# A change to a kernel

A Trainium2 kernel in raw Bass. Each change is traced through the code before it is run; then its result is given, and at the end why.

## The inputs

From the reference program:

~~~python
kernel_name = 'mk_lm_tower_d2_tok_ids512_r4_0f3d0c'
~~~

The reference program's inputs, by name, type and shape:

~~~text
x: int32 [4, 512]
L0_tok_emb_table: float32 [16, 89]
L0_tok_proj_w: float32 [528, 39]
L0_tok_proj_b: float32 [39]
L0_attn_W_q: float32 [8, 128, 64]
L0_attn_W_k: float32 [8, 128, 64]
L0_attn_W_v: float32 [8, 128, 64]
L0_attn_W_o: float32 [8, 64, 128]
L0_ffn_router_w: float32 [128, 4]
L0_ffn_router_b: float32 [4]
L0_ffn_enc_w1: float32 [4, 128, 256]
L0_ffn_enc_b1: float32 [4, 256]
L0_ffn_enc_w2: float32 [4, 256, 256]
L0_ffn_enc_b2: float32 [4, 256]
L0_ffn_enc_g: float32 [4, 256]
L0_ffn_enc_beta: float32 [4, 256]
L0_ffn_attn_in_w: float32 [4, 256, 768]
L0_ffn_attn_in_b: float32 [4, 768]
L0_ffn_attn_out_w: float32 [4, 256, 256]
L0_ffn_attn_out_b: float32 [4, 256]
L0_ffn_lstm_wi_f: float32 [4, 256, 1024]
L0_ffn_lstm_wh_f: float32 [4, 256, 1024]
L0_ffn_lstm_b_f: float32 [4, 1024]
L0_ffn_lstm_wi_b: float32 [4, 256, 1024]
L0_ffn_lstm_wh_b: float32 [4, 256, 1024]
L0_ffn_lstm_b_b: float32 [4, 1024]
L0_ffn_sig_w1: float32 [4, 512, 256]
L0_ffn_sig_b1: float32 [4, 256]
L0_ffn_sig_w2: float32 [4, 256, 256]
L0_ffn_sig_b2: float32 [4, 256]
L0_ffn_tan_w1: float32 [4, 512, 256]
L0_ffn_tan_b1: float32 [4, 256]
L0_ffn_tan_w2: float32 [4, 256, 256]
L0_ffn_tan_b2: float32 [4, 256]
L0_ffn_dec_w1: float32 [4, 256, 256]
L0_ffn_dec_b1: float32 [4, 256]
L0_ffn_dec_w2: float32 [4, 256, 128]
L0_ffn_dec_b2: float32 [4, 128]
L0_ffn_dec_g: float32 [4, 128]
L0_ffn_dec_beta: float32 [4, 128]
L1_attn_A_log: float32 [64]
L1_attn_B_mat: float32 [64, 128]
L1_attn_C_mat: float32 [128, 64]
L1_attn_D_vec: float32 [128]
L1_attn_dt_w: float32 [1, 128]
L1_attn_dt_b: float32 [1]
L1_attn_gamma: float32 [128]
L1_attn_beta: float32 [128]
L1_ffn_W1: float32 [128, 128]
L1_ffn_b1: float32 [128]
L1_ffn_W2: float32 [128, 128]
L1_ffn_b2: float32 [128]
~~~

## The kernel

This version passes the check below. Parts that the changes do not touch are left out, as marked.

~~~python
import concourse.bass as bass
from concourse import mybir
# ... lines 3 to 8 stand in the diff
ACT = mybir.ActivationFunctionType
AX = mybir.AxisListType
P = 128
B, S, D = 4, 512, 128
TOK = B * S
TILES = TOK // P
BT = S // P
EPS = 1e-5
VOCAB, D_EMB = 16, 89
# ... lines 18 to 21 left out
BF = B * N_FRAMES
AH, ADK = 8, 64
E, DM, NH, DH = 4, 256, 16, 16
KH = DM // P
G4 = 4 * DM
NST = 64
def columns(*widths):
    at, out = 0, {}
# ... lines 30 to 34 left out
ATT, ATT_W = columns(("aow", KH * DM), ("wi", 2 * KH * G4))
# ... lines 36 to 38 left out
BLOCKS = G4 // P
# ... lines 40 to 60 left out
class Core:
    def __init__(self, nc, ctx):
        self.nc, self.ctx = nc, ctx
        self.bank = [ctx.enter_context(nc.psum_tensor(f"bank{i}", [P, 512], F32)) for i in range(8)]
# ... lines 65 to 69 left out
    def sb(self, ctx, name, shape, dt=F32):
        return ctx.enter_context(self.nc.sbuf_tensor(name, shape, dt))
    def sems(self, tag, names):
        made = [self.stage.enter_context(self.nc.semaphore(f"{tag}_{n}")) for n in names.split()]
        self.made += made
        return made
    def run(self, stage, d):
        self.made = []
# ... lines 78 to 80 left out
def embed(core, d):
    nc = core.nc
    half = BF // 2 * VOCAB
    with ExitStack() as ctx:
# ... lines 85 to 102 left out
        loaded, zeroed, placed, cast, hot, dft_done, squared, summed, mag_ready, enc_done, enc_ready, h_done, h_kept = \
# ... lines 104 to 214 left out
def causal_attention(core, d):
    nc, bank = core.nc, core.bank
    PAIRS_IN = AH // 2
# ... lines 218 to 222 left out
    with ExitStack() as ctx:
# ... lines 224 to 230 left out
        pT = core.sb(ctx, "apT", [P, 2, 5, S])
        negmax = core.sb(ctx, "anegmax", [P, 2, BT, 2])
# ... lines 233 to 253 left out
        with nc.Block() as block:
# ... lines 255 to 420 left out
            def _(act):
# ... lines 422 to 425 left out
                def exponent(u):
                    pair, qt = divmod(u, BT)
                    for head in range(2):
                        act.wait_ge(maxed, 2 * u + head + 1)
                        if pair >= 2 and head == 0:
                            act.wait_ge(turned, 5 * (pair - 1))
                        nc.scalar.activation(p[:, pair % 2, head, qt, 0:width(qt)],
                                             bank[SCORE_BANKS[u % 2][head]][:, 0:width(qt)], ACT.Exp,
                                             bias=negmax[:, pair % 2, qt, head:head + 1],
                                             accum_out=total[:, pair % 2, qt, head:head + 1]).then_inc(exped, 1)
# ... lines 436 to 441 left out
                def keep_values(pair):
                    b, n = divmod(pair, PAIRS_IN)
                    act.wait_ge(valued, pair + 1)
                    nc.scalar.activation(qT[:, n, b * S:(b + 1) * S], bank[6][:], ACT.Copy).then_inc(out_kept, 1)
# ... lines 446 to 463 left out
def router(core, d):
    nc = core.nc
    with ExitStack() as ctx:
# ... lines 467 to 474 left out
        loaded, logits_mm, step, shifted_ready, ex_ready = core.sems("ro", "loaded mm step shifted ex")
        with nc.Block() as block:
# ... lines 477 to 488 left out
            def _(dve):
# ... lines 490 to 493 left out
                nc.vector.tensor_tensor(logit[:], core.bank[0][:, 0:TILES * E].rearrange("p (t e) -> p t e", e=E),
                                        rb[:].unsqueeze(1).broadcast_to([P, TILES, E]), ALU.add).then_inc(step, 1)
                dve.wait_ge(step, 1)
                nc.vector.tensor_reduce(top[:], logit[:], AX.X, ALU.max).then_inc(step, 1)
                dve.wait_ge(step, 2)
                nc.vector.tensor_tensor(shifted[:], logit[:], wide(top[:]), ALU.subtract).then_inc(shifted_ready, 1)
                dve.wait_ge(ex_ready, 1)
                nc.vector.tensor_reduce(total[:], ex[:], AX.X, ALU.add).then_inc(step, 1)
# ... lines 502 to 506 left out
            def _(act):
                act.wait_ge(shifted_ready, 1)
                nc.scalar.activation(ex[:], shifted[:], ACT.Exp).then_inc(ex_ready, 1)
def experts_encode(core, d):
    nc, bank = core.nc, core.bank
    with ExitStack() as ctx:
        steps = E * B
        w = core.sb(ctx, "ew", [P, 2, ENC_W])
        cols = core.sb(ctx, "ecols", [P, 2, COLS_W])
        rows = core.sb(ctx, "erows", [P, 2, 2, 2, DM])
        qbs = core.sb(ctx, "eqbs", [P, 2, KH])
        h1 = core.sb(ctx, "eh1", [P, 2, KH, S])
        h2 = core.sb(ctx, "eh2", [P, 2, BT, DM])
# ... lines 520 to 527 stand in the diff
        var = core.sb(ctx, "evar", [P, BT])
        std = core.sb(ctx, "estd", [P, BT])
        rstd = core.sb(ctx, "erstd", [P, BT])
        (qbs_done, h1_mm, h1_kept, h2_mm, h2_kept, stats_done, mv_done, var_done, std_done, rstd_done, normed,
         hn_turned, hT_kept, qk_mm, q_kept, k_kept, v_mm, v_kept) = core.sems(
# ... lines 533 to 539 stand in the diff
            width = {"ew1": DM, "ew2": DM, "qkv": 3 * DM}[name]
            at = ENC[name] + part * width + lo
            return w[:, s // B % 2, at:at + n]
        def col(s, name, part):
            return cols[:, s // B % 2, COLS[name] + part:COLS[name] + part + 1]
# ... lines 545 to 548 left out
        with nc.Block() as block:
            @block.sync
            def _(sp):
                def load_expert(e):
                    half = e % 2
                    for lo, hi, signal in ((0, ENC["ew2"], ew1_in), (ENC["ew2"], ENC["qkv"], ew2_in),
                                           (ENC["qkv"], ENC_W, qkv_in)):
                        sp.dma_start(w[:, half, lo:hi], d["w_encode"][e, :, lo:hi]).then_inc(signal[half], 16)
                        if lo == 0:
                            sp.dma_start(cols[:, half], d["cols"][e]).then_inc(vectors_in[half], 16)
                            for n, name in enumerate(("eb2", "vb")):
                                for twice in range(2):
# ... lines 561 to 589 stand in the diff
                def encode1(b):
# ... lines 591 to 619 left out
                def project(b, side):
# ... lines 621 to 654 left out
            def _(dve):
                def norm(b):
                    if b % B == 0:
                        half = b // B % 2
                        dve.wait_ge(vectors_in[half], 5 * 16 * (b // B // 2 + 1))
                        nc.vector.tensor_scalar(qbs[:, half], cols[:, half, COLS["qb"]:COLS["qb"] + KH],
                                                float(DH) ** -0.5, None, ALU.mult).then_inc(qbs_done, 1)
                    for pair in range(2):
                        dve.wait_ge(h2_mm, 2 * b + pair + 1)
                        nc.vector.tensor_tensor(h2[:, b % 2, 2 * pair:2 * pair + 2],
                                                bank[2 + pair][:].rearrange("p (t n) -> p t n", t=2), rows[:, b // B % 2, 0],
# ... lines 666 to 676 left out
                    dve.wait_ge(rstd_done, b + 1)
# ... lines 678 to 708 stand in the diff
                        dve.wait_ge(v_mm, 2 * b + pair + 1)
                        nc.vector.tensor_tensor(
                            vx[:, b % 2, 2 * pair:2 * pair + 2, :, 0:DH].rearrange("p t h r -> p (t h) r"),
# ... lines 712 to 720 stand in the diff
                    if b % B == 0:
# ... lines 722 to 725 left out
                                             ).then_inc(h1_kept, 1)
# ... lines 727 to 742 stand in the diff
                    if b < steps - 1:
                        relu(b + 1)
                    act.wait_ge(hn_turned, b + 1)
# ... lines 746 to 754 stand in the diff
                        act.wait_ge(qbs_done, b // B + 1)
# ... lines 756 to 768 stand in the diff
    nc, bank = core.nc, core.bank
    core.lstm = core.ctx.enter_context(ExitStack())
    core.wh = core.sb(core.lstm, "wh", [P, 2 * E * KH * G4])
    (wh_in,) = core.sems("ba", "whin")
# ... lines 773 to 785 stand in the diff
        on = core.xn[:, 0:BT * NH * DH // D].rearrange("p t d -> p (t d)").rearrange(
            "p (t h r) -> p t h r", t=BT, h=NH)
# ... lines 788 to 819 stand in the diff
            return bank[(2, 3, 4, 7)[n] if slab == SLABS - 1 else 7]
        def project_bank(slab, n):
            return bank[(4, 7)[n] if slab == SLABS - 1 else 7]
# ... lines 823 to 834 stand in the diff
                def load_out_weights(e):
                    sp.dma_start(w[:, 0:ATT["wi"]], d["w_attend"][e, :, 0:ATT["wi"]]).then_inc(out_w_in, 16)
                def load_in_weights(e, way):
                    lo, hi = (ATT["wi"] + (way + n) * KH * G4 for n in range(2))
                    sp.dma_start(w[:, lo:hi], d["w_attend"][e, :, lo:hi]).then_inc(wi_in[way], 16)
                def load_columns(e):
                    sp.dma_start(cols[:], d["cols"][e]).then_inc(cols_in, 16)
                def store_products(slab, way):
# ... lines 843 to 919 stand in the diff
                                                pT[:, h % RING, kt], start=kt == 0, stop=kt == BT - 1)
                    last.then_inc(valued, 1)
                def turn_values(slab, qt):
                    if qt == 0:
                        pe.wait_ge(o_kept, 4 * (slab + 1))
                        if slab > 0:
                            pe.wait_ge(z_kept, NH * slab)
                    elif slab < SLABS - 1:
                        pe.wait_ge(on_done, BT * slab + qt)
                    for g in range(4):
                        last = nc.tensor.transpose(turn_bank(slab, qt)[:, g * P:(g + 1) * P],
                                                   o[:, g, qt * P:(qt + 1) * P], core.ident[:])
                    last.then_inc(o_turned, 1)
                def turn_divided(slab, k):
                    pe.wait_ge(on_done, BT * (slab + 1))
                    if k > 0 and slab < SLABS - 1:
                        pe.wait_ge(oT_kept, KH * slab + k)
                    for qt in range(BT):
                        last = nc.tensor.transpose(turn_bank(slab, k)[:, qt * P:(qt + 1) * P],
                                                   on[:, qt, k * NH // KH:(k + 1) * NH // KH].rearrange("p h r -> p (h r)"),
                                                   core.ident[:])
                    last.then_inc(on_turned, 1)
                def project(slab, m):
# ... lines 943 to 952 left out
                    last.then_inc(a_mm, 1)
                def product(slab, n, k):
                    way, block = divmod(n, BLOCKS)
                    if k == 0:
                        held = len(LATE_BANKS) if slab == SLABS - 1 else 1
                        if n == 0:
                            pe.wait_ge(a_kept, KH * (slab + 1))
                        elif n >= held:
# ... lines 961 to 964 left out
                    last = nc.tensor.matmul(product_bank(slab, n)[:], w[:, at:at + P], aT[:, k], start=k == 0,
# ... lines 966 to 1013 stand in the diff
                    turn_divided(SLABS - 1, k)
                for m in range(KH):
                    project(SLABS - 1, m)
                for n in range(NH):
                    for k in range(KH):
                        product(SLABS - 1, n, k)
# ... lines 1020 to 1030 stand in the diff
                    if qt == 0 and slab > 0:
                        dve.wait_ge(on_turned, KH * slab)
                        dve.wait_ge(on_done, BT * slab)
                    nc.vector.reciprocal(inv[:, qt], heads[:, :, DH]).then_inc(inverted, 1)
                    dve.wait_ge(inverted, BT * slab + qt + 1)
                    nc.vector.tensor_tensor(on[:, qt], heads[:, :, 0:DH],
                                            inv[:, qt].unsqueeze(2).broadcast_to([P, NH, DH]), ALU.mult).then_inc(on_done, 1)
                def keep_product(slab, n):
                    way, block = divmod(n, BLOCKS)
                    dve.wait_ge(z_mm, NH * slab + n + 1)
                    if n == 0 and slab % B == 0:
                        dve.wait_ge(cols_in, 16 * (slab // B + 1))
                    if block == 0 and slab > 0:
                        dve.wait_ge(z_stored[way], 16 * slab)
# ... lines 1045 to 1073 stand in the diff
                    divide(SLABS - 1, qt)
                for n in range(NH):
                    keep_product(SLABS - 1, n)
# ... lines 1077 to 1085 stand in the diff
                    pool.wait_ge(part1, j + 1)
                    if j > 0:
                        pool.wait_ge(part3, j)
                    nc.gpsimd.tensor_tensor(rest[:], negated, parts[0], ALU.subtract).then_inc(rested, 1)
                    pool.wait_ge(rested, j + 1)
# ... lines 1091 to 1110 stand in the diff
                        act.wait_ge(o_turned, g)
                    nc.scalar.activation(o[:, g % 4], bank[6][:], ACT.Copy).then_inc(o_kept, 1)
                def keep_divided(slab, k):
                    act.wait_ge(on_turned, KH * slab + k + 1)
                    if k == 0 and slab > 0:
                        act.wait_ge(a_mm, KH * slab)
                    nc.scalar.activation(oT[:, k], turn_bank(slab, k)[:], ACT.Copy).then_inc(oT_kept, 1)
                def keep_projected(slab, m):
                    act.wait_ge(a_mm, KH * slab + m + 1)
                    if m == 0 and slab > 0:
                        act.wait_ge(z_mm, NH * slab)
                    if m == 0 and slab % B == 0:
# ... lines 1123 to 1147 stand in the diff
                for m in range(KH):
                    keep_projected(SLABS - 1, m)
CHAINS = ((0, 0), (1, 0), (0, 1), (1, 1))
PARTS = 3
QUARTERS = 4
# ... lines 1153 to 1156 left out
HS_STEPS = 32
TURN = 2 * HS_STEPS
def recurrence(core, d):
    nc, bank = core.nc, core.bank
    chains = len(CHAINS)
    pairs = E // 2
    with ExitStack() as ctx:
        region = core.wh
        parts = core.sb(ctx, "lparts", [P, 2, pairs, KH, PARTS, 2, QUARTERS, 256], BF16)
# ... lines 1166 to 1170 left out
        half = core.sb(ctx, "lhalf", [P, chains, 2, BLOCKS, ROWS_OF_8])
# ... lines 1172 to 1188 left out
        def four(name):
            return core.sems("ls", " ".join(f"{name}{x}" for x in range(chains)))
        (made, turned, paired, summed, gated, multiplied, celled, tanhed, stated, rest1, ready, placed) = (
            four(n) for n in ("made", "turned", "paired", "summed", "gated", "multiplied", "celled", "tanhed", "stated", "rest1",
                              "ready", "placed"))
        zx_in = [core.sems("ls", "zxin00 zxin01"), core.sems("ls", "zxin10 zxin11")]
        hs_out = [core.sems("ls", "hsout00 hsout01"), core.sems("ls", "hsout10 hsout11")]
        part1, rested, part2, part3 = core.sems("ls", "part1 rested part2 part3")
        def load_zx(sp, way, c, buf):
            first = c * ZX_STEPS if way == 0 else c * -ZX_STEPS + (S - ZX_STEPS)
# ... lines 1199 to 1201 left out
        def store_hs(sp, way, c, buf):
            first = c * HS_STEPS if way == 0 else c * -HS_STEPS + (S - HS_STEPS)
# ... lines 1204 to 1206 left out
        def piece(i):
            return region[:, i * 2048:(i + 1) * 2048]
        def part(i, n):
# ... lines 1210 to 1253 left out
        with nc.Block() as block:
# ... lines 1255 to 1271 left out
            def _(dve):
# ... lines 1273 to 1276 left out
                def sum_pairs(x, t):
                    dve.wait_ge(placed[x], t + 1)
                    dve.wait_ge(turned[x], t + 1)
                    rows = tz[:, x].rearrange("p (n m r) -> p m n r", n=BLOCKS, r=ROWS_OF_8)
# ... lines 1281 to 1384 left out
def experts_after(core, d):
    nc, bank = core.nc, core.bank
    STEPS = E * B
    Y_BANK = 2
    HALVES = B // 2
    IN, OWN, OUT = range(3)
    TURN_BANKS = {IN: (4, 5, 3, 4), OUT: (7, 6, 0, 1)}
    DT_BANKS, U_BANKS = (6, 0), (7, 1)
    STATE_BANKS = (5, 2, 3, 4)
# ... lines 1394 to 1396 left out
        rows = core.sb(ctx, "crows", [P, 2, 3 * D])
# ... lines 1398 to 1903 left out
def pack(x, **w):
# ... lines 1905 to 1912 left out
    def rows(a):
# ... lines 1914 to 1957 left out
    wh = n.stack([permute_gates(spread(ff["lstm_wh_" + c])) for c in "fb"])
    wh = wh.reshape(2, E // 2, 2, KH, P, BLOCKS, 4, 32)
# ... lines 1960 to 1973 left out
def build(nc, d):
# ... lines 1975 to 1981 stand in the diff
            core.run(phase, d)
# ... lines 1983 to 2005 left out
~~~

## The check

Each version is built for the chip and then run in the instruction-level simulator with its race detector on. The run must end, and the outputs must be finite and agree with the reference within bounds. A version can fail by a data race, a semaphore race, a deadlock, NaN or inf, wrong values, a read of memory that it has not written, or a refusal by the build. The simulator fills memory that was never written with NaN and refuses most reads of bytes that still belong to an earlier tile. The race detector takes semaphore waits and drains, with what follows from them, as order. Queue order serves between TensorE's matmuls and transposes, except in the row-tile case below; on another engine it does not order a compute instruction's write after an earlier compute instruction's read, whatever the distance. It also counts as data races, when nothing orders them, two engines on one PSUM bank and 32-partition quadrant, reads included; two matmuls from different row tiles of one tiling mode into one bank and quadrant; and two Pool instructions in which different Q7 cores both read or both write the same 16 partitions, the cores being counted from each operand's start partition. A wait on an engine's compute instruction covers its earlier compute instructions. Most reads of SBUF or PSUM bytes last written under another tensor's name are refused, padding included.

## Change 1, to the kernel above

~~~diff
--- before.py
+++ after.py
@@ -3,6 +3,7 @@
 from contextlib import ExitStack
 import numpy as np
 F32 = mybir.dt.float32
+F32R = mybir.dt.float32r
 BF16 = mybir.dt.bfloat16
 I32 = mybir.dt.int32
 ALU = mybir.AluOpType
@@ -520,8 +521,8 @@
         hn = core.sb(ctx, "ehn", [P, 2, BT, DM])
         hT = core.sb(ctx, "ehT", [P, 2, KH, S])
         qk = core.sb(ctx, "eqk", [P, 2, KH, S])
-        rest = core.sb(ctx, "erest", [P, 2, KH, S])
-        parts = core.sb(ctx, "eparts", [P, 2, 2, 3, KH, S], BF16)
+        high = core.sb(ctx, "ehigh", [P, 2, 2, KH, S], F32R)
+        low = core.sb(ctx, "elow", [P, 2, 2, KH, S])
         vx = core.sb(ctx, "evx", [P, 2, BT, NH, DH + 1])
         stats = core.sb(ctx, "estats", [P, BT, 6])
         mv = core.sb(ctx, "emv", [P, BT, 2])
@@ -533,7 +534,7 @@
             "ee", "qbs h1mm h1kept h2mm h2kept stats mv var std rstd normed hnturned hTkept qkmm qkept kkept "
                   "vmm vkept")
         ew1_in, ew2_in, qkv_in, vectors_in = (core.sems("ee", f"{n}0 {n}1") for n in ("ew1", "ew2", "qkv", "vec"))
-        part1, part2, part3, rested = (core.sems("ee", f"{n}q {n}k") for n in ("p1", "p2", "p3", "rest"))
+        high_done, low_done = (core.sems("ee", f"{n}q {n}k") for n in ("high", "low"))
         qk_out = [core.sems("ee", "qout0 qout1"), core.sems("ee", "kout0 kout1")]
         vx_out = core.sems("ee", "vout0 vout1")
         def weight(s, name, part, lo, n):
@@ -561,29 +562,29 @@
                                     sp.dma_start(rows[:, half, n, twice], d["rows"][e, ROWS[name]:ROWS[name] + DM]
                                                  .partition_broadcast(P)).then_inc(vectors_in[half], 16)
                 def store_part(b, side, part):
-                    sp.wait_ge((part1, part2, part3)[part][side], b + 1)
-                    sp.dma_start(d["qk"][b, side, part].rearrange("(c p) n -> p c n", p=P),
-                                 parts[:, b % 2, side, part]).then_inc(qk_out[side][b % 2], 16)
-                def store_later_parts(b):
+                    sp.wait_ge((high_done, low_done)[part][side], b + 1)
+                    src = high[:, b % 2, side].bitcast(F32) if part == 0 else low[:, b % 2, side]
+                    sp.dma_start(d["qk"][b, side, part].rearrange("(c p) n -> p c n", p=P), src
+                                 ).then_inc(qk_out[side][b % 2], 16)
+                def store_low_parts(b):
                     for side in (1, 0):
-                        for part in (1, 2):
-                            store_part(b, side, part)
+                        store_part(b, side, 1)
                 load_expert(0)
                 load_expert(1)
                 for b in range(steps):
                     for side in (1, 0):
                         store_part(b, side, 0)
                     if b > 0:
-                        store_later_parts(b - 1)
+                        store_low_parts(b - 1)
                     sp.wait_ge(v_kept, 2 * b + 2)
                     sp.dma_start(d["vx"][b], vx[:, b % 2].rearrange("p t h r -> p (t h r)")
                                  ).then_inc(vx_out[b % 2], 16)
                     if b % B == B - 1 and b // B + 2 < E:
                         load_expert(b // B + 2)
-                store_later_parts(steps - 1)
+                store_low_parts(steps - 1)
                 for parity in range(2):
                     for side in range(2):
-                        sp.wait_ge(qk_out[side][parity], steps // 2 * 48)
+                        sp.wait_ge(qk_out[side][parity], steps // 2 * 32)
                     sp.wait_ge(vx_out[parity], steps // 2 * 16)
             @block.tensor
             def _(pe):
@@ -678,31 +679,22 @@
                     for t in range(BT):
                         nc.vector.tensor_scalar(hn[:, b % 2, t], h2[:, b % 2, t], mv[:, t, 0:1], rstd[:, t:t + 1],
                                                 ALU.subtract, ALU.mult).then_inc(normed, 1)
-                def leave_rest(b, side):
-                    dve.wait_ge(part1[side], b + 1)
-                    if b > 0:
-                        dve.wait_ge(part3[side], b)
-                    nc.vector.tensor_tensor(rest[:, side], qk[:, side], parts[:, b % 2, side, 0], ALU.subtract
-                                            ).then_inc(rested[side], 1)
-                def last_parts(b):
-                    for side in (1, 0):
-                        dve.wait_ge(part2[side], b + 1)
-                        nc.vector.tensor_tensor(parts[:, b % 2, side, 2], rest[:, side], parts[:, b % 2, side, 1],
-                                                ALU.subtract).then_inc(part3[side], 1)
+                def low_part(b, side):
+                    dve.wait_ge(high_done[side], b + 1)
+                    nc.vector.tensor_tensor(low[:, b % 2, side], qk[:, side], high[:, b % 2, side].bitcast(F32), ALU.subtract
+                                            ).then_inc(low_done[side], 1)
                 norm(0)
                 for b in range(steps):
                     for c in range(KH):
                         dve.wait_ge(qk_mm, 4 * b + c + 1)
                         if b > 0:
-                            dve.wait_ge(rested[1], b)
+                            dve.wait_ge(low_done[1], b)
                         nc.vector.tensor_scalar(qk[:, 1, c], bank[6 + c][:], col(b, "kb", c), None,
                                                 ALU.add).then_inc(k_kept, 1)
-                    if b > 0:
-                        last_parts(b - 1)
                     if b < steps - 1:
                         norm(b + 1)
                     else:
-                        leave_rest(b, 1)
+                        low_part(b, 1)
                     if b >= 2:
                         dve.wait_ge(vx_out[b % 2], b // 2 * 16)
                     for pair in range(2):
@@ -712,9 +704,8 @@
                             bank[4 + pair][:].rearrange("p (t r) -> p t r", r=DH),
                             rows[:, b // B % 2, 1].rearrange("p t (h r) -> p (t h) r", r=DH), ALU.add).then_inc(v_kept, 1)
                     if b < steps - 1:
-                        leave_rest(b, 1)
-                    leave_rest(b, 0)
-                last_parts(steps - 1)
+                        low_part(b, 1)
+                    low_part(b, 0)
             @block.scalar
             def _(act):
                 def relu(b):
@@ -727,16 +718,11 @@
                 def root(b):
                     act.wait_ge(var_done, b + 1)
                     nc.scalar.activation(std[:], var[:], ACT.Sqrt).then_inc(std_done, 1)
-                def first_part(b, side):
+                def high_part(b, side):
                     act.wait_ge((q_kept, k_kept)[side], 2 * b + 2)
                     if b >= 2:
-                        act.wait_ge(qk_out[side][b % 2], b // 2 * 48)
-                    nc.scalar.activation(parts[:, b % 2, side, 0], qk[:, side], ACT.Copy).then_inc(part1[side], 1)
-                def second_parts(b):
-                    for side in (1, 0):
-                        act.wait_ge(rested[side], b + 1)
-                        nc.scalar.activation(parts[:, b % 2, side, 1], rest[:, side], ACT.Copy
-                                             ).then_inc(part2[side], 1)
+                        act.wait_ge(qk_out[side][b % 2], b // 2 * 32)
+                    nc.scalar.activation(high[:, b % 2, side], qk[:, side], ACT.Copy).then_inc(high_done[side], 1)
                 relu(0)
                 root(0)
                 for b in range(steps):
@@ -746,9 +732,7 @@
                     for k in range(KH):
                         nc.scalar.activation(hT[:, b % 2, k], bank[4 + k][:], ACT.Identity, scale=col(b, "eg", k),
                                              bias=col(b, "ebeta", k)).then_inc(hT_kept, 1)
-                    if b > 0:
-                        second_parts(b - 1)
-                    first_part(b, 1)
+                    high_part(b, 1)
                     if b < steps - 1:
                         root(b + 1)
                     if b % B == 0:
@@ -756,13 +740,14 @@
                     for c in range(KH):
                         act.wait_ge(qk_mm, 4 * b + KH + c + 1)
                         if b > 0:
-                            act.wait_ge(rested[0], b)
+                            act.wait_ge(low_done[0], b)
                         nc.scalar.activation(qk[:, 0, c], bank[6 + c][:], ACT.Identity, scale=float(DH) ** -0.5,
                                              bias=qbs[:, b // B % 2, c:c + 1]).then_inc(q_kept, 1)
-                    first_part(b, 0)
-                second_parts(steps - 1)
-PAIRS = ((0, 0), (0, 1), (0, 2), (1, 0), (1, 1), (2, 0))
-KROWS = len(PAIRS) * DH
+                    high_part(b, 0)
+HALF = P // 2
+HIGH_ROWS, MAX_ROWS, LOW_ROWS = 2 * DH, 3, DH
+SCORE_ROWS = HIGH_ROWS + MAX_ROWS + LOW_ROWS
+STAGED = 4
 RING = 8
 ZX_STEPS = 16
 def experts_attend(core, d):
@@ -773,13 +758,14 @@
     with ExitStack() as ctx:
         w = core.sb(ctx, "bw", [P, ATT_W])
         cols = core.sb(ctx, "bcols", [P, COLS_W])
-        qp = core.sb(ctx, "bqp", [KROWS + 3, NH, S], BF16)
-        kp = core.sb(ctx, "bkp", [KROWS + 3, NH, S], BF16)
+        qp = core.sb(ctx, "bqp", [P, NH // 2, S], F32R)
+        kp = core.sb(ctx, "bkp", [P, NH // 2, S], F32R)
+        staged = core.sb(ctx, "bstaged", [P, STAGED, 2, S])
         vx = core.sb(ctx, "bvx", [P, 2, BT, NH, DH + 1])
         pT = core.wh[:].rearrange("p (r t s) -> p r t s", r=RING, t=BT)
-        negmax = core.sb(ctx, "bnegmax", [P, NH, BT])
-        maxparts = core.sb(ctx, "bmaxparts", [P, 2, BT, 3], BF16)
-        rest = core.sb(ctx, "brest", [P, BT])
+        negmax = core.sb(ctx, "bnegmax", [P, NH // 2, 2, BT])
+        maxparts = core.sb(ctx, "bmaxparts", [P, 2, BT, P], BF16)
+        rest = core.sb(ctx, "brest", [P, 2, BT])
         ident16 = core.sb(ctx, "bident", [P, P], BF16)
         o = core.sb(ctx, "bo", [P, 4, S])
         inv = core.sb(ctx, "binv", [P, BT, NH])
@@ -788,32 +774,27 @@
         oT = core.xT[:, 0:KH * S].rearrange("p (k n) -> p k n", k=KH)
         aT = core.xT[:, KH * S:2 * KH * S].rearrange("p (k n) -> p k n", k=KH)
         zs = core.sb(ctx, "bzs", [P, 2, S // ZX_STEPS, BLOCKS, ZX_STEPS])
-        (zeroed, scored, maxed, part1, part2, part3, rested, rows_mm, rows_kept, scored_t, exped, valued,
+        (copied, zeroed, scored, maxed, part1, part2, part3, rested, rows_mm, rows_kept, scored_t, exped, valued,
          o_kept, o_turned, inverted, on_done, on_turned, oT_kept, a_mm, a_kept, z_mm, z_kept) = core.sems(
-            "ba", "zeroed scored maxed part1 part2 part3 rested rowsmm rowskept scoredt exped valued okept "
+            "ba", "copied zeroed scored maxed part1 part2 part3 rested rowsmm rowskept scoredt exped valued okept "
                   "oturned inverted on onturned oTkept amm akept zmm zkept")
-        qk_in = core.sems("ba", "qkin0 qkin1")
+        staged_in = core.sems("ba", "stagedin0 stagedin1")
         vx_in = core.sems("ba", "vxin0 vxin1")
         z_stored = core.sems("ba", "zstored0 zstored1")
         out_w_in, cols_in = core.sems("ba", "outw cols")
         wi_in = core.sems("ba", "wi0 wi1")
         SLABS = E * B
-        HEADS = SLABS * NH
-        HEADS_IN = 2 * len(PAIRS) * 16
-        TURN_AT, PRODUCTS_AT = 6, 11
-        PRODUCTS_IN_STEP = (1, 2, 1, 2, 1, 2, 1, 2, 1, 2, 1)
-        LAST_STEP = HEADS + 6
+        STEPS = NH // 2
+        PAIRS = SLABS * STEPS
+        LAST_STEP = PAIRS + 3
+        TURN_AT, PIECES_IN_STEP = 3, 3
+        PIECES_IN = 2 * 2 * 3 * 16
+        COPY_AHEAD = 5
         LATE_BANKS = (7, 5, 0, 1)
-        def products_of(j):
-            at = (j - PRODUCTS_AT) % NH
-            slab = (j - PRODUCTS_AT) // NH - 1
-            if slab < 0 or at >= len(PRODUCTS_IN_STEP):
-                return slab, 0, 0
-            first = sum(PRODUCTS_IN_STEP[:at])
-            return slab, first, first + PRODUCTS_IN_STEP[at]
-        def turned_in(j):
-            slab = (j - TURN_AT) // NH - 1
-            return (slab, (j - TURN_AT) % NH) if 0 <= slab < SLABS - 1 else (slab, -1)
+        def earlier(j, place):
+            slab = (j - TURN_AT) // STEPS - 1
+            piece = (j - TURN_AT) % STEPS * PIECES_IN_STEP + place
+            return slab, piece if 0 <= slab < SLABS - 1 else -1
         def product_bank(slab, n):
             return bank[LATE_BANKS[n % len(LATE_BANKS)] if slab == SLABS - 1 else 7]
         def turn_bank(slab, n):
@@ -823,12 +804,16 @@
         with nc.Block() as block:
             @block.sync
             def _(sp):
-                def load_heads(slab, half):
-                    heads = slice(half * NH // 2, (half + 1) * NH // 2)
-                    for side, dst in ((0, qp), (1, kp)):
-                        for n, pair in enumerate(PAIRS):
-                            src = d["qk"][slab, side, pair[side]].rearrange("(h r) n -> r h n", r=DH)
-                            sp.dma_start(dst[n * DH:(n + 1) * DH, heads], src[:, heads]).then_inc(qk_in[half], 16)
+                def load_pairs(quarter):
+                    slab, first = divmod(2 * quarter, STEPS)
+                    for side, rows in ((0, ((0, 0), (0, DH), (1, HIGH_ROWS + MAX_ROWS))),
+                                       (1, ((0, 0), (1, DH), (0, HIGH_ROWS + MAX_ROWS)))):
+                        for part, at in rows:
+                            src = d["qk"][slab, side, part].rearrange("(p two r) n -> two r p n", two=2, r=DH)
+                            for half in range(2):
+                                lo = half * HALF + at
+                                sp.dma_start(staged[lo:lo + DH, quarter % 2 * 2:quarter % 2 * 2 + 2, side],
+                                             src[half][:, first:first + 2]).then_inc(staged_in[quarter % 2], 16)
                 def load_values(slab):
                     sp.dma_start(vx[:, slab % 2].rearrange("p t h r -> p (t h r)"), d["vx"][slab]
                                  ).then_inc(vx_in[slab % 2], 16)
@@ -843,77 +828,87 @@
                     sp.wait_ge(z_kept, NH * slab + BLOCKS * (way + 1))
                     sp.dma_start(d["zx"][way, slab // B, slab % B], zs[:, way].rearrange("p c n t -> p (c n t)")
                                  ).then_inc(z_stored[way], 16)
-                load_heads(0, 0)
+                sp.wait_ge(zeroed, 2)
+                for quarter in range(2):
+                    load_pairs(quarter)
                 load_values(0)
-                load_heads(0, 1)
                 load_out_weights(0)
                 load_columns(0)
                 for way in range(2):
                     load_in_weights(0, way)
-                for slab in range(SLABS + 1):
-                    if 0 < slab < SLABS:
-                        sp.wait_ge(scored_t, BT * NH * slab)
-                        load_heads(slab, 1)
-                    if slab >= 2:
-                        store_products(slab - 2, 1)
-                        if (slab - 2) % B == B - 1 and slab < SLABS:
-                            sp.wait_ge(z_mm, NH * (slab - 1))
-                            load_in_weights((slab - 1) // B, 1)
-                            load_columns((slab - 1) // B)
-                    if slab < SLABS - 1:
-                        if slab > 0:
-                            sp.wait_ge(valued, NH * slab)
-                        load_values(slab + 1)
-                        sp.wait_ge(scored_t, BT * NH * slab + BT * NH // 2)
-                        load_heads(slab + 1, 0)
-                    if slab > 0:
-                        if slab == SLABS:
-                            sp.wait_ge(valued, NH * SLABS)
-                            sp.dma_start(core.wh[:], d["wh"]).then_inc(wh_in, 16)
-                        if slab % B == 0 and slab < SLABS:
-                            sp.wait_ge(a_mm, KH * slab)
-                            load_out_weights(slab // B)
-                        store_products(slab - 1, 0)
-                        if slab % B == 0 and slab < SLABS:
-                            sp.wait_ge(z_mm, NH * (slab - 1) + BLOCKS)
-                            load_in_weights(slab // B, 0)
-                store_products(SLABS - 1, 1)
+                for quarter in range(2, 4):
+                    sp.wait_ge(copied, 4 * (quarter - 1))
+                    load_pairs(quarter)
+                for j in range(PAIRS + 1):
+                    slab, at = divmod(j, STEPS)
+                    quarter = j // 2 + 4
+                    if j % 2 == 0 and 2 * quarter < PAIRS:
+                        sp.wait_ge(copied, 4 * (quarter - 1))
+                        load_pairs(quarter)
+                    if at == 1 and slab >= 2:
+                        store_products(slab - 2, 0)
+                        if (slab - 2) % B == B - 1:
+                            sp.wait_ge(z_mm, NH * (slab - 2) + BLOCKS)
+                            load_in_weights((slab - 1) // B, 0)
+                    if at == 3:
+                        if slab < SLABS - 1:
+                            if slab > 0:
+                                sp.wait_ge(valued, NH * slab)
+                            load_values(slab + 1)
+                        if slab >= 2:
+                            store_products(slab - 2, 1)
+                            if (slab - 2) % B == B - 1:
+                                sp.wait_ge(z_mm, NH * (slab - 1))
+                                load_in_weights((slab - 1) // B, 1)
+                                load_columns((slab - 1) // B)
+                    if at == 6 and slab >= 1 and slab % B == 0:
+                        sp.wait_ge(a_mm, KH * slab)
+                        load_out_weights(slab // B)
+                store_products(SLABS - 2, 0)
+                sp.wait_ge(valued, NH * SLABS)
+                sp.dma_start(core.wh[:], d["wh"]).then_inc(wh_in, 16)
+                store_products(SLABS - 2, 1)
+                for way in range(2):
+                    store_products(SLABS - 1, way)
                 for way in range(2):
                     sp.wait_ge(z_stored[way], 16 * SLABS)
                 sp.wait_ge(wh_in, 16)
             @block.tensor
             def _(pe):
                 def score(j, qt):
-                    h = j % NH
-                    if qt == 0 and h % (NH // 2) == 0:
-                        pe.wait_ge(qk_in[h // (NH // 2)], HEADS_IN * (j // NH + 1))
-                    if BT * j + qt >= 2:
-                        pe.wait_ge(maxed, BT * j + qt - 1)
-                    nc.tensor.matmul(bank[qt % 2][:], qp[0:KROWS, h, qt * P:(qt + 1) * P], kp[0:KROWS, h],
-                                     start=True, stop=True).then_inc(scored, 1)
+                    if qt == 0:
+                        pe.wait_ge(copied, 2 * (j + 1))
+                    if BT * j + qt > 0:
+                        pe.wait_ge(maxed, 2 * (BT * j + qt))
+                    for half in range(2):
+                        rows = slice(half * HALF, half * HALF + SCORE_ROWS)
+                        nc.tensor.matmul(bank[half][:], qp[rows, j % STEPS, qt * P:(qt + 1) * P], kp[rows, j % STEPS],
+                                         start=True, stop=True).then_inc(scored, 1)
                 def turn_maxima(j):
                     pe.wait_ge(part3, j + 1)
                     if j > 0:
-                        pe.wait_ge(rows_kept, j)
+                        pe.wait_ge(rows_kept, 2 * j)
                     for qt in range(BT):
-                        last = nc.tensor.matmul(bank[5][KROWS:KROWS + 3, qt * P:(qt + 1) * P],
-                                                maxparts[:, j % 2, qt], ident16[:], start=True, stop=True)
+                        last = nc.tensor.matmul(bank[5][:, qt * P:(qt + 1) * P], maxparts[:, j % 2, qt], ident16[:],
+                                                start=True, stop=True)
                     last.then_inc(rows_mm, 1)
                 def score_t(j, kt):
-                    h, n = j % NH, BT * j + kt
+                    n = 2 * (BT * j + kt)
                     if kt == 0:
-                        pe.wait_ge(rows_kept, j + 1)
-                    if n >= 3:
-                        pe.wait_ge(exped, n - 2)
-                    nc.tensor.matmul(bank[2 + n % 3][:], kp[:, h, kt * P:(kt + 1) * P], qp[:, h], start=True,
-                                     stop=True).then_inc(scored_t, 1)
+                        pe.wait_ge(rows_kept, 2 * (j + 1))
+                    if n >= 2:
+                        pe.wait_ge(exped, n - 1)
+                    for half in range(2):
+                        rows = slice(half * HALF, half * HALF + SCORE_ROWS)
+                        nc.tensor.matmul(bank[2 + (n + half) % 3][:], kp[rows, j % STEPS, kt * P:(kt + 1) * P],
+                                         qp[rows, j % STEPS], start=True, stop=True).then_inc(scored_t, 1)
                 def values(g, kt):
                     slab = g // 4
                     if kt == 0 and g % 4 == 0:
                         pe.wait_ge(vx_in[slab % 2], 16 * (slab // 2 + 1))
                     if kt == 0 and g > 0:
                         pe.wait_ge(o_kept, g)
-                    pe.wait_ge(exped, BT * (4 * g + 3) + kt + 1)
+                    pe.wait_ge(exped, 2 * (BT * (2 * g + 1) + kt + 1))
                     for c in range(4):
                         h = 4 * g + c
                         last = nc.tensor.matmul(bank[6][32 * c:32 * c + DH + 1, :], vx[:, slab % 2, kt, h % NH],
@@ -966,48 +961,46 @@
                                             stop=k == KH - 1)
                     if k == KH - 1:
                         last.then_inc(z_mm, 1)
-                pe.wait_ge(zeroed, 3)
+                def piece_of_earlier(j, place):
+                    slab, piece = earlier(j, place)
+                    if piece < 0:
+                        return
+                    if piece < BT:
+                        turn_values(slab, piece)
+                    elif piece < BT + KH:
+                        turn_divided(slab, piece - BT)
+                    elif piece < BT + 2 * KH:
+                        project(slab, piece - BT - KH)
+                    else:
+                        for k in range(KH):
+                            product(slab, piece - BT - 2 * KH, k)
+                pe.wait_ge(zeroed, 5)
                 for j in range(LAST_STEP):
-                    slab, at = turned_in(j)
-                    made, first, end = products_of(j)
-                    if j < HEADS:
+                    if j < PAIRS:
                         score(j, 0)
+                    if 2 <= j < PAIRS + 2:
+                        score_t(j - 2, 2)
+                    piece_of_earlier(j, 0)
+                    if j < PAIRS:
                         score(j, 1)
-                    if 2 <= j < HEADS + 2:
-                        for kt in range(3):
-                            score_t(j - 2, kt)
-                    if at == 1:
-                        turn_values(slab, 1)
-                    elif at == 2:
-                        turn_values(slab, 3)
-                    elif at == 3:
-                        turn_divided(slab, 0)
-                    elif at == 4:
-                        project(slab, 0)
-                    elif end > first:
-                        for k in range(KH):
-                            product(made, first, k)
-                    if j < HEADS:
+                    if 2 <= j < PAIRS + 2:
+                        score_t(j - 2, 3)
+                    if 1 <= j < PAIRS + 1:
+                        turn_maxima(j - 1)
+                    piece_of_earlier(j, 1)
+                    if j < PAIRS:
                         score(j, 2)
-                    if 2 <= j < HEADS + 2:
-                        score_t(j - 2, 3)
-                    if j < HEADS:
+                    if 1 <= j < PAIRS + 1:
+                        score_t(j - 1, 0)
+                    if j >= 3:
+                        for kt in (0, 1) if j % 2 == 1 else (2, 3):
+                            if j >= 3 + kt // 2:
+                                values((j - 3 - kt // 2) // 2, kt)
+                    if j < PAIRS:
                         score(j, 3)
-                    if 1 <= j < HEADS + 1:
-                        turn_maxima(j - 1)
-                    if j >= 6:
-                        values((j - 6) // 4, (j - 6) % 4)
-                    if at == 0:
-                        turn_values(slab, 0)
-                    elif at == 1:
-                        turn_values(slab, 2)
-                    elif at == 3:
-                        turn_divided(slab, 1)
-                    elif at == 4:
-                        project(slab, 1)
-                    elif end > first + 1:
-                        for k in range(KH):
-                            product(made, end - 1, k)
+                    if 1 <= j < PAIRS + 1:
+                        score_t(j - 1, 1)
+                    piece_of_earlier(j, 2)
                 for qt in range(BT):
                     turn_values(SLABS - 1, qt)
                 for k in range(KH):
@@ -1020,11 +1013,12 @@
             @block.vector
             def _(dve):
                 def largest(j, qt):
-                    dve.wait_ge(scored, BT * j + qt + 1)
-                    if j >= NH and qt == 0:
-                        dve.wait_ge(part3, j - NH + 1)
-                    nc.vector.tensor_reduce(negmax[:, j % NH, qt:qt + 1], bank[qt % 2][:], AX.X, ALU.max,
-                                            negate=True).then_inc(maxed, 1)
+                    for half in range(2):
+                        dve.wait_ge(scored, 2 * (BT * j + qt) + half + 1)
+                        if j >= STEPS and qt == 0 and half == 0:
+                            dve.wait_ge(part3, j - STEPS + 1)
+                        nc.vector.tensor_reduce(negmax[:, j % STEPS, half, qt:qt + 1], bank[half][:], AX.X, ALU.max,
+                                                negate=True).then_inc(maxed, 1)
                 def divide(slab, qt):
                     heads = turn_bank(slab, qt)[:].rearrange("p (h r) -> p h r", r=32)
                     dve.wait_ge(o_turned, BT * slab + qt + 1)
@@ -1045,29 +1039,28 @@
                     nc.vector.tensor_scalar(zs[:, way, :, block],
                                             product_bank(slab, n)[:].rearrange("p (c t) -> p c t", t=ZX_STEPS),
                                             cols[:, COLS["lb"] + n:COLS["lb"] + n + 1], None, ALU.add).then_inc(z_kept, 1)
-                nc.vector.memset(kp[KROWS:KROWS + 3], 1.0).then_inc(zeroed, 1)
+                def piece_of_earlier(j, place):
+                    slab, piece = earlier(j, place)
+                    if 0 <= piece < BT:
+                        divide(slab, piece)
+                    elif piece >= BT + 2 * KH:
+                        keep_product(slab, piece - BT - 2 * KH)
+                nc.vector.memset(staged[:, :, 0], 0.0).then_inc(zeroed, 1)
                 nc.vector.tensor_copy(ident16[:], core.ident[:]).then_inc(zeroed, 1)
                 nc.vector.memset(bank[6][:], 0.0).then_inc(zeroed, 1)
+                nc.vector.memset(maxparts[:], 0.0).then_inc(zeroed, 1)
                 for j in range(LAST_STEP + 1):
-                    slab, at = turned_in(j)
-                    earlier, first_before, end_before = products_of(j - 1)
-                    made, first, end = products_of(j)
-                    if end_before > first_before + 1:
-                        keep_product(earlier, end_before - 1)
-                    if at == 1:
-                        divide(slab, 0)
-                    elif at == 2:
-                        divide(slab, 2)
-                    if j < HEADS:
+                    if j > 0:
+                        piece_of_earlier(j - 1, 2)
+                    if j < PAIRS:
                         largest(j, 0)
+                    if j < LAST_STEP:
+                        piece_of_earlier(j, 0)
+                    if j < PAIRS:
                         largest(j, 1)
-                    if end > first:
-                        keep_product(made, first)
-                    if at == 1:
-                        divide(slab, 1)
-                    elif at == 2:
-                        divide(slab, 3)
-                    if j < HEADS:
+                    if j < LAST_STEP:
+                        piece_of_earlier(j, 1)
+                    if j < PAIRS:
                         largest(j, 2)
                         largest(j, 3)
                 for qt in range(BT):
@@ -1077,9 +1070,10 @@
             @block.gpsimd
             def _(pool):
                 def split(j):
-                    negated = negmax[:, j % NH]
-                    parts = [maxparts[:, j % 2, :, n] for n in range(3)]
-                    pool.wait_ge(maxed, BT * (j + 1))
+                    negated = negmax[:, j % STEPS]
+                    columns_of = maxparts[:, j % 2].rearrange("p t (h c) -> p h t c", h=2)
+                    parts = [columns_of[:, :, :, HIGH_ROWS + n] for n in range(MAX_ROWS)]
+                    pool.wait_ge(maxed, 2 * BT * (j + 1))
                     if j >= 2:
                         pool.wait_ge(rows_mm, j - 1)
                     nc.gpsimd.tensor_copy(parts[0], negated).then_inc(part1, 1)
@@ -1091,20 +1085,35 @@
                     nc.gpsimd.tensor_copy(parts[1], rest[:]).then_inc(part2, 1)
                     pool.wait_ge(part2, j + 1)
                     nc.gpsimd.tensor_tensor(parts[2], rest[:], parts[1], ALU.subtract).then_inc(part3, 1)
-                for j in range(HEADS):
+                def copy_pair(j):
+                    quarter = j // 2
+                    pool.wait_ge(staged_in[quarter % 2], PIECES_IN * (quarter // 2 + 1))
+                    if j >= STEPS:
+                        pool.wait_ge(scored_t, 2 * BT * (j - STEPS + 1))
+                    for side, to in ((0, qp), (1, kp)):
+                        nc.gpsimd.tensor_copy(to[:, j % STEPS], staged[:, j % STAGED, side]).then_inc(copied, 1)
+                nc.gpsimd.memset(staged[:, :, 1], 1.0).then_inc(zeroed, 1)
+                for j in range(COPY_AHEAD):
+                    copy_pair(j)
+                pool.wait_ge(zeroed, 5)
+                for j in range(PAIRS):
                     split(j)
+                    if j + COPY_AHEAD < PAIRS:
+                        copy_pair(j + COPY_AHEAD)
             @block.scalar
             def _(act):
                 def keep_rows(j):
                     act.wait_ge(rows_mm, j + 1)
-                    nc.scalar.activation(qp[KROWS:KROWS + 3, j % NH], bank[5][KROWS:KROWS + 3, :], ACT.Copy
-                                         ).then_inc(rows_kept, 1)
-                def exponent(j, kt):
-                    n = BT * j + kt
-                    act.wait_ge(scored_t, n + 1)
-                    if j >= RING:
-                        act.wait_ge(valued, (j - RING) // 4 * 4 + kt + 1)
-                    nc.scalar.activation(pT[:, j % RING, kt], bank[2 + n % 3][:], ACT.Exp).then_inc(exped, 1)
+                    for half in range(2):
+                        rows = slice(half * HALF + HIGH_ROWS, half * HALF + HIGH_ROWS + MAX_ROWS)
+                        nc.scalar.activation(qp[rows, j % STEPS], bank[5][rows, :], ACT.Copy).then_inc(rows_kept, 1)
+                def exponents(j, kt):
+                    for half in range(2):
+                        n, h = 2 * (BT * j + kt) + half, 2 * j + half
+                        act.wait_ge(scored_t, n + 1)
+                        if h >= RING:
+                            act.wait_ge(valued, (h - RING) // 4 * 4 + kt + 1)
+                        nc.scalar.activation(pT[:, h % RING, kt], bank[2 + n % 3][:], ACT.Exp).then_inc(exped, 1)
                 def keep_values(g):
                     act.wait_ge(valued, 4 * (g + 1))
                     if g % 4 == 0 and g > 0:
@@ -1123,25 +1132,27 @@
                         act.wait_ge(cols_in, 16 * (slab // B + 1))
                     nc.scalar.activation(aT[:, m], project_bank(slab, m)[:], ACT.Identity,
                                          bias=cols[:, COLS["aob"] + m:COLS["aob"] + m + 1]).then_inc(a_kept, 1)
+                def piece_of_earlier(j, place):
+                    slab, piece = earlier(j, place)
+                    if BT <= piece < BT + KH:
+                        keep_divided(slab, piece - BT)
+                    elif BT + KH <= piece < BT + 2 * KH:
+                        keep_projected(slab, piece - BT - KH)
                 for j in range(LAST_STEP):
-                    slab, at = turned_in(j)
-                    if j >= 10 and j % 4 == 2:
-                        keep_values((j - 10) // 4)
-                    if at == 4:
-                        keep_divided(slab, 1)
-                    elif at == 5:
-                        keep_projected(slab, 1)
-                    if 2 <= j < HEADS + 2:
-                        for kt in range(3):
-                            exponent(j - 2, kt)
-                    if at == 3:
-                        keep_divided(slab, 0)
-                    elif at == 4:
-                        keep_projected(slab, 0)
-                    if 2 <= j < HEADS + 2:
-                        exponent(j - 2, 3)
-                    if 1 <= j < HEADS + 1:
+                    if j >= 5 and j % 2 == 1:
+                        keep_values((j - 5) // 2)
+                    if 2 <= j < PAIRS + 2:
+                        exponents(j - 2, 2)
+                    piece_of_earlier(j, 0)
+                    if 2 <= j < PAIRS + 2:
+                        exponents(j - 2, 3)
+                    if 1 <= j < PAIRS + 1:
                         keep_rows(j - 1)
+                    piece_of_earlier(j, 1)
+                    if 1 <= j < PAIRS + 1:
+                        exponents(j - 1, 0)
+                        exponents(j - 1, 1)
+                    piece_of_earlier(j, 2)
                 keep_values(SLABS * 4 - 1)
                 for k in range(KH):
                     keep_divided(SLABS - 1, k)
@@ -1975,7 +1986,7 @@
     with ExitStack() as ctx:
         core = Core(nc, ctx)
         d["zx"] = nc.dram_tensor("zx", (2, E, B, P, S * BLOCKS), F32, kind="Internal").ap()
-        d["qk"] = nc.dram_tensor("qk", (E * B + 1, 2, 3, DM, S), BF16, kind="Internal").ap()
+        d["qk"] = nc.dram_tensor("qk", (E * B, 2, 2, DM, S), F32, kind="Internal").ap()
         d["vx"] = nc.dram_tensor("vx", (E * B, P, BT * NH * (DH + 1)), F32, kind="Internal").ap()
         d["hs"] = nc.dram_tensor("hs", (2, KH, E, B, P, S), F32, kind="Internal").ap()
         for phase in PHASES:
~~~

### Trace

1. Hunks in order.
 - Header: the F32R dtype is added.
 - Encode buffers: `rest` and bf16 `parts` give way to `high` (F32R) and `low` (F32); semaphores `high_done` and `low_done` replace four pairs.
 - Encode sync: two stores per side and step, totals 48 become 32.
 - Encode vector and scalar: `low_part` and `high_part`.
 - Constants: SCORE_ROWS = 32 + 3 + 16 = 51, HALF = 64, STAGED = 4.
 - Attend buffers: `qp`, `kp` [P, 8, S] F32R, new `staged`, `negmax` by pair and half, `maxparts` 128 columns wide, semaphores `copied` and `staged_in`.
 - Attend sync: `load_pairs` after `sp.wait_ge(zeroed, 2)`, and a loop by pair.
 - Attend tensor: scores in two row halves into banks 0 and 1, transposed scores into banks 2 to 4, maxima into bank 5.
 - Attend vector: four `zeroed` increments, maxima per half.
 - Attend pool: one `zeroed` increment, `copy_pair`, `split`.
 - Attend scalar: `keep_rows` and `exponents` per half.
 - Build: `d["qk"]` becomes F32 with two parts.

2. Encode space. The removed buffers take 2·2·512·4 = 8192 B and 2·2·3·2·512·2 = 24576 B, together 32768. `high` and `low` take 16384 B each, together 32768. There is no growth.

3. Encode reuse. Is `low[:, b % 2, side]` overwritten while the store of step b−2 reads it? `low_part` waits only for `high_done[side]` >= b+1. That increment follows `act.wait_ge(qk_out[side][b % 2], b // 2 * 32)`. At b=2 the value 32 needs both stores of step 0, high and low. Step 2's stores come later, since they wait on `high_done` >= 3. The order carries over to DVE, so the suspicion closes. The `qk` rewrite waits for `low_done` >= b on both sides. Final waits: 8 steps of each parity, times 2 DMAs, times 16 = 256, and `steps // 2 * 32` = 256.

4. Row layout. q has high at rows 0 and 16, low at 35; k has high at 0, low at 16, high at 35. The products are high·high, high·low and low·high. Rows 32 to 34 hold zeros in `qp` at `score` and ones in `kp`, from `staged` sides 0 and 1. The loads never touch those rows. The second half sits at 64, and its maximum rows at 96 to 98, start partitions that match the tiles. `maxparts` columns h·64+32+n turn into bank 5 rows 32 to 34 and 96 to 98, which `keep_rows` reads. The shapes [P, 2, BT] agree in `split`.

5. Are the F32R operands rounded before use? `qp` and `kp` are written as F32R by `nc.gpsimd.tensor_copy` and `nc.scalar.activation`, and all 128 partitions of `staged` are set. GpSimd touches no PSUM here. No illegal operand appears.

6. Attend space. `qp` and `kp` stay at 16384 B each. `staged` adds 4·2·512·4 = 16384 B and `maxparts` grows to 2048 B. The buffers that can be counted are 18432 (w), 32768, 16384, 8704 (vx), 65536 (wh), 2048, 8192 (o) and 32768 (zs), about 184832 B, plus the shared `xT`, `xn` and others. The shared allocations are left out, so the total cannot be formed; nothing printed shows an overflow.

7. Row tiles and PSUM. Can the two halves meet in one bank? `score` puts half 0 in bank 0 and half 1 in bank 1, each time after `maxed` >= 2(BT·j+qt). In `score_t` at n=4, the halves use banks 3 and 4, last used by n=1 and n=2. The wait is `exped` >= 3, which covers those exponents, and each of them waited for its matmul. At n=2, the banks are 4 and 2; half 1 reuses the bank of n=0, and `exped` >= 1 covers that. Different row tiles in one bank are therefore separated by semaphores.

8. Ring and progress. `values(0, 0)` at j=3 needs `exped` >= 2·(4+0+1) = 10, that is pair 1 with kt 0, issued by ACT in trip 2. Head 8 (pair 4, kt 0) at trip 5 needs `valued` >= 1, made at PE trip 3. `keep_values(0)` at trip 5 needs 4, reached at PE trip 4. At j=8, `copy_pair(8)` comes after `split(3)` and waits for `scored_t` >= 8, all of pair 0, which PE finishes in trip 2. The last pair, 127, gets score_t kt 3 at j=129, values kt 2 and 3 at j=130, and LAST_STEP = 131. No cycle shows.

9. `staged` reuse. `load_pairs(2)` waits for `copied` >= 4, pairs 0 and 1 of both sides. Each quarter posts 2·3·2 = 12 DMAs, 192, equal to PIECES_IN. Quarter 2 needs 384 on `staged_in[0]`. These close.

10. First use of `staged`. Who must finish before the first DMAs? DVE writes side 0: `nc.vector.memset(staged[:, :, 0], 0.0).then_inc(zeroed, 1)`. Pool writes side 1: `nc.gpsimd.memset(staged[:, :, 1], 1.0).then_inc(zeroed, 1)`. SP starts after `sp.wait_ge(zeroed, 2)`. But DVE's next instruction is `nc.vector.tensor_copy(ident16[:], core.ident[:]).then_inc(zeroed, 1)`, on the same semaphore and with no wait on Pool.

11. Does anything hold back that second increment? The DVE list has no `wait_ge` before its four setup instructions. So 2 is reached by DVE memset plus Pool memset, or by DVE memset plus the `ident16` copy while Pool's memset is still running. The Trainium skill's overview says the engines are independent and ordered only by semaphores. In the second case, `load_pairs(0)` writes k rows of `staged[..., side 1]` while Pool may still write 1.0 over the same partitions. The value 2 does not identify the Pool increment.

12. Other waits on `zeroed`. PE and Pool wait for 5, the sum of four DVE increments and one Pool increment, so those are unambiguous and cover `bank[6]`, `ident16` and `maxparts`. Pool's first `copy_pair` runs before that but waits on `staged_in`, which inherits only what SP's wait established. Only the wait for 2 is weak.

13. Weighing. The arithmetic, ring and bank checks close. The one fault is the SP wait for 2 on a semaphore that two engines increment without mutual order, DVE able to supply both counts. It is met at the start of the attend phase, and a detector following semaphore order sees it whichever memset is faster. It should be reported at the wait as a semaphore race; the underlying unordered write of `staged` side 1 by Pool and DMA would be the data-race face of the same fault and ranks second.

Verdict before the run: it fails with a semaphore race (chance of passing: 6 in 100).

### Result

The version failed with a semaphore race.

~~~text
SemaphoreRace: SP (I-5241) waits for semaphore $189 ba_zeroed >= 2, which can be met by Pool (I-16037) (incremented it to 1), DVE (I-13031) (incremented it to 2) and also by DVE (I-13031) (incremented it to 2), DVE (I-13032) (incremented it to 3), DVE (I-13033) (incremented it to 4), DVE (I-13034) (incremented it to 5): on hardware the wait may pass after either.
~~~

## Trying a fix

Steps 10 and 11 found this: SP (I-5241) waits for ba_zeroed ($189) >= 2, while Pool (I-16037) makes one increment and DVE (I-13031 to I-13034) makes four. The repair must count both memsets; only the total of 5 names both engines.

~~~diff
--- before.py
+++ after.py
@@ -829,5 +829,5 @@
                     sp.dma_start(d["zx"][way, slab // B, slab % B], zs[:, way].rearrange("p c n t -> p (c n t)")
                                  ).then_inc(z_stored[way], 16)
-                sp.wait_ge(zeroed, 2)
+                sp.wait_ge(zeroed, 5)
                 for quarter in range(2):
                     load_pairs(quarter)
~~~

Five increments exist in all, so the wait for 5 has a single way to be met and covers both writes of `staged` before the first load. None of the five follows a wait on an SP load, so no cycle arises, and no space is added. The remaining risk is a fault hidden so far, in later synchronisation at left-out lines or in the values from the F32R products; that weighs less than the clean count. Chance of passing: 77 in 100.

The patched version passed the check.

The pass confirms that SP's wait for 5, the total of all five setup increments, has one way to be met; values and later synchronisation, left as risks, passed too. The patched version was not run on a chip. The patch cures the fault and keeps the whole change, with more order than needed: SP's first loads now also follow the writes of `ident16`, `bank[6]` and `maxparts`. No other printed place needs mending.

## Why change 1 failed

The rule comes from the message and the check: a wait must not be satisfiable by different increments. An increment that a wait did not count, and that could meet it in place of a counted one, is safe only when ordered after the wait, or after the increments that it did count; Pool's had neither order.

Before the change `zeroed` had only DVE increments, and PE waited for all three.

A chip could be harmed. The Trainium skill's overview page orders engines only by semaphores. If two DVE counts come first, Pool may still write 1.0 over k rows of `staged` side 1 that `load_pairs` has filled.

The trace in hindsight. Steps 10 and 11 decided it, and the message confirms the alternative that they name. Step 12's claim that the waits for 5 are unambiguous holds too, and the patch gives SP that same wait. The pass of the patched version settles for the simulator the space total that step 6 left open for the left-out allocations, the bank order of step 7, the progress of step 8 and the F32R operands of step 5. The data race of Pool against the DMA, ranked second in step 13, is absent from the patched version because a wait for 5 requires the Pool memset.

To carry over. When a change adds a second engine's increment to a setup semaphore, check each wait below the total: each increment that it may leave uncounted, and that could meet it in place of a counted one, must be ordered after the wait or after the increments that it counts. If one engine's own increments can reach the value, the wait does not show that the other engine's write is done; a wait that needs some increments of both engines can still be met in more than one way.
